# A change to a kernel

A Trainium2 kernel in Tile. Each change is traced through the code before it is run; then its result is given, and at the end why.

## The inputs

The reference program's inputs, by name, type and shape:

~~~text
x: float32 [3125, 256]
src: int32 [53125]
dst: int32 [53125]
L0_gnn_W1: float32 [256, 256]
L0_gnn_b1: float32 [256]
L0_gnn_W2: float32 [256, 256]
L0_gnn_b2: float32 [256]
L0_ffn_Wr: float32 [256, 8]
L0_ffn_br: float32 [8]
L0_ffn_ln_g: float32 [8, 256]
L0_ffn_ln_b: float32 [8, 256]
L0_ffn_W1: float32 [8, 256, 1024]
L0_ffn_b1: float32 [8, 1024]
L0_ffn_W2: float32 [8, 1024, 256]
L0_ffn_b2: float32 [8, 256]
L1_gnn_W: float32 [8, 256, 32]
L1_gnn_a: float32 [8, 160]
L1_ffn_gate_w: float32 [256, 16]
L1_ffn_gate_b: float32 [16]
L1_ffn_w1: float32 [16, 256, 512]
L1_ffn_b1: float32 [16, 512]
L1_ffn_w2: float32 [16, 512, 256]
L1_ffn_b2: float32 [16, 256]
L1_ffn_gamma: float32 [256]
L1_ffn_beta: float32 [256]
~~~

## The kernel

This version passes the check below. Parts that the changes do not touch are left out, as marked.

~~~python
from contextlib import ExitStack
import concourse.bass as bass
import concourse.tile as tile
from concourse import mybir
from concourse._compat import with_exitstack
F32 = mybir.dt.float32
BF16 = mybir.dt.bfloat16
F16 = mybir.dt.float16
I32 = mybir.dt.int32
AF = mybir.ActivationFunctionType
OP = mybir.AluOpType
AX = mybir.AxisListType
PSUM = bass.MemoryType.PSUM
DRAM = bass.MemoryType.DRAM
# ... lines 15 to 17 left out
N = 3125
D = 256
P = 125
NB = N // P
# ... lines 22 to 25 left out
HEADS = 8
HD = D // HEADS
ZW = D + 1
HW = D + HEADS
TG = T // 4
T2 = 464
NP = T2 // 2
# ... lines 33 to 35 left out
US = 256
@with_exitstack
def kernel_body(
# ... lines 39 to 56 left out
    f1_wr: bass.AP,
    f1_br: bass.AP,
    f1_w1: bass.AP,
    f1_b1: bass.AP,
    f1_w2: bass.AP,
    f1_b2: bass.AP,
# ... lines 63 to 65 left out
):
    nc = tc.nc
    V = nc.vector
    const = ctx.enter_context(tc.tile_pool(name="const", bufs=1))
    dram = ctx.enter_context(tc.tile_pool(name="dram", bufs=1, space=DRAM))
    small = ctx.enter_context(tc.tile_pool(name="small", bufs=4))
    srci = const.tile([P, EC], I32)
    nc.sync.dma_start(srci, src.rearrange("(p c) -> p c", c=EC))
    dsti = const.tile([P, EC], I32)
# ... lines 75 to 81 left out
    V.tensor_scalar(ident, diff, 0.0, None, op0=OP.is_equal)
    identb = const.tile([128, 128], BF16)
    V.tensor_scalar(identb, diff, 0.0, None, op0=OP.is_equal)
    row = const.tile([128, T2], F32)
    nc.gpsimd.iota(row, pattern=[[1, T2]], base=0, channel_multiplier=0,
                   allow_small_or_imprecise_dtypes=True)
    pcol = const.tile([128, 1], F32)
    nc.gpsimd.iota(pcol, pattern=[[0, 1]], base=0, channel_multiplier=1,
                   allow_small_or_imprecise_dtypes=True)
    minus_row = const.tile([128, 1], F32)
    V.tensor_scalar(minus_row, pcol, -1.0, -1.0, op0=OP.mult, op1=OP.add)
# ... lines 93 to 101 left out
    def layernorm(o, i, on_act=False):
        stats = small.tile([P, NB, 6], F32, name="stats", bufs=1)
        mv = small.tile([P, NB, 2], F32, name="mv", bufs=1)
        for b in range(NB):
            V.bn_stats(stats[:, b], i[:, b])
            V.bn_aggr(mv[:, b], stats[:, b])
        sd = small.tile([P, NB], F32, name="sd", bufs=1)
        nc.scalar.activation(sd, mv[:, :, 1], AF.Sqrt, bias=eps_t[:P])
        rs = small.tile([P, NB], F32, name="rs", bufs=1)
        V.reciprocal(rs, sd)
        if on_act:
            off = small.tile([P, NB], F32, name="off", bufs=1)
            V.scalar_tensor_tensor(off, mv[:, :, 0], -1.0, rs, op0=OP.mult, op1=OP.mult)
            for b in range(NB):
                nc.scalar.activation(o[:, b], i[:, b], AF.Identity, bias=off[:, b:b + 1],
                                     scale=rs[:, b:b + 1])
            return
        for b in range(NB):
            V.tensor_scalar(o[:, b], i[:, b], mv[:, b, 0:1], rs[:, b:b + 1],
                            op0=OP.subtract, op1=OP.mult)
    def transposed(psum, o, i):
# ... lines 123 to 125 left out
        nc.scalar.copy(o, pt)
    loc = const.tile([TE, T], F32)
    didx = const.tile([TE, T], I32)
    blk = const.tile([1, T], I32)
# ... lines 130 to 132 left out
    didx2 = const.tile([TE, T2], I32)
    loc2 = const.tile([TE, T2], F32)
    blk2 = const.tile([1, NP], I32)
    loc_dram = dram.tile([T2, TE], F16)
    pen_dram = dram.tile([T2, TE], BF16)
# ... lines 138 to 140 left out
    def gnn0_nodes(table):
        with tc.tile_pool(name="g0d", bufs=1) as dpool, \
                tc.tile_pool(name="g0dw", bufs=2) as work, \
                tc.tile_pool(name="g0dps", bufs=2, space=PSUM) as psum:
# ... lines 145 to 149 left out
            xn = dpool.tile([P, NB, D], F32)
            layernorm(xn, xa, on_act=True)
            nc.gpsimd.tensor_add(xa, xa, bias[:, None, :].to_broadcast([P, NB, D]))
# ... lines 153 to 155 left out
            for b in range(NB):
                xt = work.tile([128, 2, P], F32)
                transposed(psum, xt, xn[:, b])
# ... lines 159 to 161 left out
                both = own_z[b % 5]
                nc.scalar.copy(both[:, :2 * D], py)
                nc.sync.dma_start(table[b * P:(b + 1) * P, :], both[:, D:])
                nc.gpsimd.tensor_add(xa[:, b], xa[:, b], both[:, :D])
    table0 = dram.tile([N, ZW], F32)
    with tc.tile_pool(name="order", bufs=1) as pool, \
            tc.tile_pool(name="orderw", bufs=8) as work, \
            tc.tile_pool(name="order_ps", bufs=1, space=PSUM) as psum:
        iota = pool.tile([P, T], F16)
        V.tensor_copy(iota, row[:P, :T])
        srcf = pool.tile([P, EC], F32)
        V.tensor_copy(srcf, srci)
        quo_i = pool.tile([P, EC], I32)
        V.tensor_scalar(quo_i, srcf, 1.0 / P, None, op0=OP.mult)
# ... lines 176 to 178 left out
        V.scalar_tensor_tensor(rest, quo, -float(P), srcf, op0=OP.mult, op1=OP.add)
        neg = pool.tile([P, EC], F32)
        V.tensor_scalar(neg, rest, 0.0, None, op0=OP.is_lt)
        V.tensor_sub(quo, quo, neg)
        V.scalar_tensor_tensor(rest, neg, float(P), rest, op0=OP.mult, op1=OP.add)
        part_i = pool.tile([P, EC], I32)
        V.tensor_single_scalar(part_i, dsti, 9, op=OP.arith_shift_right)
        val = pool.tile([P, 2, EC], F32)
        V.tensor_scalar(rest, rest, 8.0, 8.0, op0=OP.mult, op1=OP.add)
        V.tensor_add(val[:, 0], rest, part_i)
        V.tensor_single_scalar(part_i, dsti, 511, op=OP.bitwise_and)
# ... lines 190 to 193 left out
        for k in range(NB):
            V.tensor_scalar(inb[:, k], quo, float(k), None, op0=OP.is_equal)
# ... lines 196 to 203 left out
        before = pool.tile([P, P], F32)
# ... lines 205 to 208 left out
        nc.tensor.matmul(p_before, before, per, start=True, stop=True)
# ... lines 210 to 213 left out
        tiles_i = pool.tile([128, NB], I32)
        V.tensor_copy(total, p_total)
        V.tensor_scalar(tiles_i, total, float(TE - 1), None, op0=OP.add)
        V.tensor_single_scalar(tiles_i, tiles_i, 7, op=OP.arith_shift_right)
# ... lines 218 to 220 left out
        V.tensor_tensor_scan(ends, tiles_f, tiles_f, 0.0, op0=OP.add, op1=OP.max)
        begin = pool.tile([P, NB], F32)
        V.tensor_sub(begin, ends[:P], tiles_f[:P])
        V.tensor_scalar(begin, begin, float(TE), -1.0, op0=OP.mult, op1=OP.add)
# ... lines 225 to 228 left out
        col_i = pool.tile([NB, 1], I32)
        V.tensor_scalar(col_i, p_col, float(TE - 1), None, op0=OP.add)
        V.tensor_single_scalar(col_i, col_i, 7, op=OP.arith_shift_right)
# ... lines 232 to 234 left out
        V.tensor_scalar(upto, diff[:NB, :NB], 0.0, None, op0=OP.is_ge)
# ... lines 236 to 240 left out
        V.tensor_scalar(past, row[:NB - 1, :T], ends_c[:NB - 1], None, op0=OP.is_ge)
# ... lines 242 to 251 left out
        for k in range(NB):
            V.scalar_tensor_tensor(cnt[:, k], cnt[:, k], begin[:, k:k + 1], inb[:, k],
                                   op0=OP.add, op1=OP.mult)
            nc.tensor.matmul(p_pos, ident[:P, :P], cnt[:, k], start=(k == 0), stop=(k == NB - 1))
        pos_i = pool.tile([P, EC], I32)
        V.tensor_copy(pos_i, p_pos)
        in_tile_i = pool.tile([P, EC], I32)
# ... lines 259 to 261 left out
        V.tensor_single_scalar(pos_i, pos_i, 7, op=OP.arith_shift_right)
# ... lines 263 to 266 left out
        for c in range(EC):
            here = work.tile([P, 2, TE], F16)
            V.tensor_scalar(here[:, 0], iota[:, :TE], in_tile[:, c:c + 1],
                            val[:, 0, c:c + 1], op0=OP.is_equal, op1=OP.mult)
# ... lines 271 to 275 left out
        code_i = pool.tile([TE, T], I32)
        V.tensor_copy(code_i, p_val[0])
        loc_i = pool.tile([TE, T], I32)
        V.tensor_single_scalar(loc_i, code_i, 3, op=OP.arith_shift_right)
        V.tensor_scalar(loc, loc_i, -1.0, None, op0=OP.add)
        V.tensor_single_scalar(code_i, code_i, 7, op=OP.bitwise_and)
        V.scalar_tensor_tensor(didx, code_i, 512.0, p_val[1], op0=OP.mult, op1=OP.add)
    def block_of(t):
        return nc.values_load(blk[0:1, t:t + 1], engines=[DVE], min_val=0, max_val=NB - 1,
                              skip_runtime_bounds_check_because="a sum of NB - 1 comparisons")
    def sources(pool, t0, g):
        s = pool.tile([TE, g, P], F32, name="s")
        V.tensor_tensor(s, loc[:, t0:t0 + g, None].to_broadcast([TE, g, P]),
                        row[:, None, :P].to_broadcast([TE, g, P]), op=OP.is_equal)
# ... lines 290 to 292 left out
    def gather(o, table, idx):
        nc.gpsimd.indirect_dma_start(
            out=o, out_offset=None, in_=table,
            in_offset=bass.IndirectOffsetOnAxis(ap=idx, axis=0))
    def whole(pool, o, i, shape, name):
        a = pool.tile(shape, I32, name=f"{name}a")
        V.tensor_copy(a, i)
        c = pool.tile(shape, I32, name=f"{name}c")
        V.tensor_single_scalar(c, a, TE - 1, op=OP.bitwise_and)
        V.tensor_single_scalar(a, a, 7, op=OP.arith_shift_right)
        V.tensor_copy(o[0], a)
        V.tensor_copy(o[1], c)
    def sort(pool, work, psum):
# ... lines 306 to 310 left out
        V.tensor_scalar(not_before, diff, 0.0, -1.0, op0=OP.is_le, op1=OP.mult)
        upto = pool.tile([TE, TE], F16, name="upto")
        V.tensor_scalar(upto, diff, 0.0, None, op0=OP.is_ge)
# ... lines 314 to 316 left out
        V.tensor_scalar(ident1, diff, 0.0, None, op0=OP.is_equal)
# ... lines 318 to 321 left out
        V.tensor_scalar(minus_loc, loc, -1.0, None, op0=OP.mult)
        iota = pool.tile([TE, T2], F16, name="iota16")
        V.tensor_copy(iota, row)
        target = pool.tile([TE, T], F32, name="target")
        V.tensor_scalar(target, didx, -float(N // 2), None, op0=OP.add)
        nowhere = pool.tile([TE, T], F32, name="nowhere")
        V.tensor_scalar(nowhere, loc, 0.0, float(TE * 512), op0=OP.is_lt, op1=OP.mult)
        same = [pool.tile([TG, T], F16, name=f"same{q}") for q in range(4)]
        prior = [pool.tile([TG, T], F16, name=f"prior{q}") for q in range(4)]
        for q in range(4):
            at = small.tile([TG, 1], F32, name="at", bufs=2)
            V.tensor_scalar(at, pcol[:TG], float(q * TG), None, op0=OP.add)
            V.tensor_scalar(same[q], blk_row[:TG], blk_col[:, q:q + 1], None, op0=OP.is_equal)
            V.scalar_tensor_tensor(prior[q], row[:TG, :T], at, same[q], op0=OP.is_gt, op1=OP.mult)
        def flags(t0):
            s = work.tile([TE, G, P], F16, name="s16")
            V.tensor_tensor(s, loc[:, t0:t0 + G, None].to_broadcast([TE, G, P]),
                            row[:, None, :P].to_broadcast([TE, G, P]), op=OP.is_equal)
# ... lines 340 to 350 left out
        pairs_i = pool.tile([128, NB], I32, name="pairs_i")
        V.tensor_scalar(pairs_i, total, float(2 * TE - 1), None, op0=OP.add)
        V.tensor_single_scalar(pairs_i, pairs_i, 8, op=OP.arith_shift_right)
# ... lines 354 to 356 left out
        V.tensor_tensor_scan(begin, pairs, pairs, 0.0, op0=OP.add, op1=OP.max)
        V.tensor_sub(begin, begin, pairs)
        V.tensor_scalar(begin, begin, float(2 * TE), None, op0=OP.mult)
        mine = pool.tile([TG, 4, NB], F16, name="mine")
        V.tensor_tensor(mine, blk_col[:, :, None].to_broadcast([TG, 4, NB]),
                        row[:TG, None, :NB].to_broadcast([TG, 4, NB]), op=OP.is_equal)
        at_begin = pool.tile([TG, 4, NB], F32, name="at_begin")
        V.tensor_mul(at_begin, mine, begin[:TG, None, :].to_broadcast([TG, 4, NB]))
# ... lines 365 to 367 left out
        for q in range(4):
# ... lines 369 to 374 left out
            V.tensor_scalar(deg, p_all, 1.0, None, op0=OP.mult)
# ... lines 376 to 388 left out
        def known():
# ... lines 390 to 396 left out
            own = upto_n[:, P - 1:P]
# ... lines 398 to 404 left out
            V.tensor_scalar(none, start, own, float(TE * 512), op0=OP.is_ge, op1=OP.mult)
# ... lines 406 to 421 left out
            V.tensor_scalar(tile_b, from_b, 1.0 / TE, None, op0=OP.mult)
            past = pool.tile([NB, T2], F16, name="past2")
            V.tensor_scalar(past, row[:NB], tile_b, None, op0=OP.is_ge)
# ... lines 425 to 430 left out
            V.tensor_add(end_b, from_b, own)
            is_b = pool.tile([NB, T2], F32, name="is_b")
            V.tensor_scalar(is_b, blkr[:NB], pcol[:NB], end_b, op0=OP.is_equal, op1=OP.mult)
# ... lines 434 to 441 left out
            V.tensor_tensor(valid, place, p_end, op=OP.is_lt)
# ... lines 443 to 446 left out
            V.tensor_scalar(pen, pen, 0.0, -BIG, op0=OP.is_gt, op1=OP.mult)
# ... lines 448 to 456 left out
            V.tensor_tensor_scan(in_block, before, keep, 0.0, op0=OP.add, op1=OP.mult)
# ... lines 458 to 465 left out
            V.scalar_tensor_tensor(on, before, 0.0, valid, op0=OP.is_equal, op1=OP.mult)
            V.tensor_mul(in_block, in_block, valid)
            V.scalar_tensor_tensor(loc2, on, float(P + 1), in_block, op0=OP.mult, op1=OP.max)
            V.scalar_tensor_tensor(blkr, blkr, float(P), in_block, op0=OP.mult, op1=OP.add)
# ... lines 470 to 478 left out
            for i, e in enumerate((0, TE - 1)):
                V.tensor_copy(edge_row[:, i], ident[:, e:e + 1].to_broadcast([TE, HEADS]))
# ... lines 481 to 485 left out
            for g in range(4):
                cols_g = slice(g * (T2 // 4), (g + 1) * (T2 // 4))
                for a, o, dt in ((in_block, loc_dram, F16), (pen, pen_dram, BF16)):
                    p_t = psum.tile([T2 // 4, TE], F32, name="p_misc")
                    nc.tensor.transpose(p_t, a[:, cols_g], ident)
                    rows = work.tile([T2 // 4, TE], dt, name=f"rows_{o.name}")
                    nc.scalar.copy(rows, p_t)
                    nc.sync.dma_start(o[cols_g], rows)
                yield
        def placed(t0, n):
            p_place = psum.tile([TE, n, 2], F32, name="p_place")
            for t1 in range(t0, t0 + n, G):
                s = work.tile([TE, G, P], F16, name="s_act")
                for j in range(G):
                    nc.scalar.activation(s[:, j], row[:, :P], AF.Abs,
                                         bias=minus_loc[:, t1 + j:t1 + j + 1])
                nc.scalar.activation(s, s, AF.Relu, scale=-1.0, bias=one)
                for h in range(0, G, 4):
# ... lines 504 to 507 left out
                    nc.scalar.copy(st, p_st)
                    p_like = psum.tile([TE, 4, TE], F32, name="p_like")
                    nc.tensor.matmul(p_like, ident1,
                                     not_before[:, None, :].to_broadcast([TE, 4, TE]),
# ... lines 512 to 516 left out
                    nc.scalar.activation(like, p_like, AF.Relu)
# ... lines 518 to 525 left out
            V.tensor_scalar(pos, p_place[:, :, 0], float(TE), None, op0=OP.mult)
# ... lines 527 to 533 left out
        def put(t0, n, parts):
            for t1 in range(t0, t0 + n, G):
                i = t1 - t0
                here = work.tile([TE, G, TE], F16, name="here2")
                V.tensor_tensor(here, parts[:, 1, i:i + G, None].to_broadcast([TE, G, TE]),
                                row[:, None, :TE].to_broadcast([TE, G, TE]), op=OP.is_equal)
                for j in range(G):
                    t = t1 + j
                    there = work.tile([TE, T2], F16, name="there2", bufs=6)
                    V.tensor_scalar(there, iota, parts[:, 0, i + j:i + j + 1],
                                    target[:, t:t + 1], op0=OP.is_equal, op1=OP.mult)
# ... lines 545 to 548 left out
        before = iter(())
        for t0 in range(0, T, B):
# ... lines 551 to 555 left out
            before = put(t0, B, parts)
        for _ in before:
            yield
        V.tensor_scalar(didx2, p_target, float(N // 2), None, op0=OP.add)
    def gnn0():
        with tc.tile_pool(name="g0", bufs=1) as pool, tc.tile_pool(name="g0w", bufs=3) as work, \
                tc.tile_pool(name="so", bufs=1) as so_pool, tc.tile_pool(name="sow", bufs=3) as so_work:
            acc = pool.tile([P, NB * ZW], F32)
            V.memset(acc, 0.0)
            G = 8
            with tc.tile_pool(name="g0ps", bufs=3, space=PSUM) as psum, \
                    tc.tile_pool(name="sops", bufs=1, space=PSUM) as so_psum:
# ... lines 568 to 570 left out
                for t0 in range(0, T, G):
                    s = sources(work, t0, G)
                    for j in range(G):
                        t = t0 + j
                        gz = work.tile([TE, ZW], F32, bufs=2 * G)
                        gather(gz, table0, didx[:, t:t + 1])
                        part = psum.tile([P, ZW], F32)
                        nc.tensor.matmul(part, s[:, j], gz, start=True, stop=True)
                        to_acc = acc[:, bass.ds(block_of(t) * ZW, ZW)]
# ... lines 580 to 586 left out
            accv = acc.rearrange("p (b f) -> p b f", f=ZW)
# ... lines 588 to 590 left out
            for b in range(NB):
                V.scalar_tensor_tensor(xa[:, b], accv[:, b, :D], rc[:, b:b + 1], xa[:, b],
                                       op0=OP.mult, op1=OP.add)
    def gnn1():
        table = dram.tile([N, HW], F32, name="table1")
        apart = dram.tile([NP, HW], F32, name="apart")
        tops = dram.tile([2, HEADS, NP], F32, name="tops")
        with tc.tile_pool(name="g1", bufs=1) as pool:
            acc = pool.tile([P, NB * HW], F32)
            nc.gpsimd.memset(acc, 0.0)
# ... lines 601 to 608 left out
            with tc.tile_pool(name="g1d", bufs=1) as dpool, \
                    tc.tile_pool(name="g1dw", bufs=3) as work, \
                    tc.tile_pool(name="g1dps", bufs=2, space=PSUM) as psum:
# ... lines 612 to 614 left out
                V.tensor_scalar(head, pcol, 32.0, None, op0=OP.is_ge)
                for edge in (64.0, 96.0):
                    V.scalar_tensor_tensor(head, pcol, edge, head, op0=OP.is_ge, op1=OP.add)
                V.tensor_scalar(a_col[:, 1], a_col[:, 1], -0.5, None, op0=OP.mult)
                for k in range(2):
                    for i in range(TC // 2):
                        V.tensor_scalar(to_head[:, i, k, 32 * i:32 * i + HEADS], row[:, :HEADS],
# ... lines 622 to 629 left out
                V.tensor_scalar(half5, a[:, 4 * D:], 0.5, None, op0=OP.mult)
# ... lines 631 to 636 left out
                xn = dpool.tile([P, NB, D], F32)
                layernorm(xn, xa)
                tail = dpool.tile([P, NB, 2 * HEADS], F32)
                for b in range(NB):
                    xt = work.tile([128, 2, P], F32)
                    transposed(psum, xt, xn[:, b])
# ... lines 643 to 645 left out
                    nc.scalar.copy(hp[:, b, :D], ph[:, :D])
# ... lines 647 to 655 left out
                for lo, hi in ((0, 112), (112, P)):
                    nc.sync.dma_start(tview[lo:hi, :, :D], hp[lo:hi, :, :D])
                    nc.sync.dma_start(tview[lo:hi, :, D:], tail[lo:hi, :, HEADS:])
            with tc.tile_pool(name="g1g", bufs=3) as gpool, \
                    tc.tile_pool(name="g1w", bufs=2) as work, \
                    tc.tile_pool(name="g1u", bufs=6) as upool, \
                    tc.tile_pool(name="g1pg", bufs=1, space=PSUM) as ps_g, \
                    tc.tile_pool(name="g1pt", bufs=2, space=PSUM) as ps_t, \
                    tc.tile_pool(name="g1ps", bufs=1, space=PSUM) as ps_s, \
                    tc.tile_pool(name="g1pp", bufs=2, space=PSUM) as ps_p:
                def block(i, engine):
                    return nc.values_load(blk2[0:1, i:i + 1], engines=[engine], min_val=0,
                                          max_val=NB - 1,
                                          skip_runtime_bounds_check_because="a sum of flags")
                PC = TC // 2
                def scores(c):
                    t0 = c * TC
                    gd = gpool.tile([TE, TC, HW], F32, name="gd")
                    for j in range(TC):
                        gather(gd[:, j], table, didx2[:, t0 + j:t0 + j + 1])
# ... lines 676 to 685 left out
                    nc.scalar.activation(st, st, AF.Relu, scale=-1.0, bias=one[:P])
# ... lines 687 to 689 left out
                    for i in range(PC):
# ... lines 691 to 714 left out
                        uses.append(f)
# ... lines 716 to 733 left out
                    nc.scalar.copy(top_of[0][:, c:c + 1], mx[:, 0:1])
                    nc.scalar.copy(top_of[1][:, c:c + 1], mx[:, n - 1:n])
                    return gd, al
                def sums(c, gd, al):
# ... lines 738 to 742 left out
                    V.tensor_tensor(s, loc2[:, t0:t0 + TC, None].to_broadcast([TE, TC, P + 1]),
                                    row[:, None, 1:P + 2].to_broadcast([TE, TC, P + 1]),
                                    op=OP.is_equal)
                    v = work.tile([TE, TC, HW], F32, name="v")
                    nc.scalar.copy(
                        v[:, :, D:].rearrange("e (i j) h -> e i j h", j=2),
                        p_ex.rearrange("e j (i r) -> e i j r", r=32)[:, :, :, :HEADS])
                    for i in range(PC):
                        V.tensor_mul(
                            v[:, 2 * i:2 * i + 2, :D].rearrange("e t (h d) -> e t h d", d=HD),
                            gd[:, 2 * i:2 * i + 2, :D].rearrange("e t (h d) -> e t h d", d=HD),
                            v[:, 2 * i:2 * i + 2, D:, None].to_broadcast([TE, 2, HEADS, HD]))
# ... lines 755 to 759 left out
                        to_acc = acc[:, bass.ds(block(pair, DVE) * HW, HW)]
                        V.tensor_add(to_acc, to_acc, part[:P])
                        on = upool.tile([128, HW], F32, name="on", bufs=3)
                        nc.scalar.copy(on[96:P + 1], part[96:])
# ... lines 764 to 766 left out
                for c in range(T2 // TC):
                    this = scores(c)
                    if last is not None:
                        sums(c - 1, *last)
                    last = this
                sums(T2 // TC - 1, *last)
            with tc.tile_pool(name="g1j", bufs=1) as jpool, \
                    tc.tile_pool(name="g1jw", bufs=3) as work, \
                    tc.tile_pool(name="g1jp", bufs=2, space=PSUM) as psum:
                for i in range(2):
                    for r in range(4):
                        nc.sync.dma_start(tops[i].rearrange("h (c r) -> h c r", r=4)[:, :, r],
                                          top_of[i][32 * r:32 * r + HEADS])
                own = jpool.tile([HEADS, 2, NP], F32)
                nc.sync.dma_start(own, tops.rearrange("i h n -> h i n"))
                fix = jpool.tile([128, 2, HW], F32)
                nc.gpsimd.memset(fix, 0.0)
                nc.sync.dma_start(fix[:, 0], apart[:128])
                nc.sync.dma_start(fix[:NP - 128, 1], apart[128:])
                off = jpool.tile([HEADS, NP], F32)
                V.tensor_scalar(off, alone_row, -1.0, BIG, op0=OP.add, op1=OP.mult)
                f = jpool.tile([HEADS, NP], F32)
                V.tensor_tensor_scan(f, off, own[:, 1], -BIG, op0=OP.add, op1=OP.max)
                m = jpool.tile([HEADS, NP], F32)
                V.memset(m[:, 0:1], -BIG)
                V.tensor_tensor(m[:, 1:], own[:, 0, 1:], f[:, :NP - 1], op=OP.max)
                more = jpool.tile([HEADS, NP], F32)
                V.memset(more[:, NP - 1:], -BIG)
                V.tensor_mul(more[:, :NP - 1], alone_row[:, :NP - 1], on_row[:, 1:])
                V.tensor_scalar(more[:, :NP - 1], more[:, :NP - 1], -1.0, BIG, op0=OP.add,
                                op1=OP.mult)
                V.tensor_tensor_scan(backwards(m, 0, NP - 1), backwards(more, 0, NP - 1),
                                     backwards(m, 0, NP - 1), -BIG, op0=OP.add, op1=OP.max)
                both = jpool.tile([HEADS, 2, NP], F32)
                V.tensor_sub(both[:, 0], own[:, 0], m)
                V.memset(both[:, 1, 0:1], 0.0)
                V.tensor_sub(both[:, 1, 1:], f[:, :NP - 1], m[:, 1:])
                V.tensor_scalar_min(both, both, 0.0)
                nc.scalar.activation(both, both, AF.Exp)
                V.tensor_mul(both[:, 0], both[:, 0], on_row)
                head_of = jpool.tile([HEADS, NP], F32)
                V.memset(head_of[:, 0:1], 0.0)
                V.tensor_mul(head_of[:, 1:], alone_row[:, :NP - 1], on_row[:, 1:])
                V.tensor_sub(head_of[:, 1:], on_row[:, 1:], head_of[:, 1:])
                V.tensor_scalar(both[:, 1], both[:, 1], -1.0, None, op0=OP.add)
                V.tensor_mul(both[:, 1], both[:, 1], head_of)
                scale = jpool.tile([128, 2, 2, HEADS], F32)
                V.memset(scale, 0.0)
                rhs = jpool.tile([128, 2, HW + HEADS], F32)
                hot = jpool.tile([128, 2, N], F32)
                number = jpool.tile([128, N], F32)
                nc.gpsimd.iota(number, pattern=[[1, N]], base=1, channel_multiplier=0,
                               allow_small_or_imprecise_dtypes=True)
                for g in range(2):
                    n = min(128, NP - g * 128)
                    for i in range(2):
                        ps = psum.tile([128, HEADS], F32, name="ps")
                        nc.tensor.transpose(ps[:n], both[:, i, g * 128:g * 128 + n],
                                            ident[:HEADS, :HEADS])
                        V.tensor_copy(scale[:n, g, i], ps[:n])
                    V.tensor_mul(rhs[:, g, :D].rearrange("q (h d) -> q h d", d=HD),
                                 fix[:, g, :D].rearrange("q (h d) -> q h d", d=HD),
                                 scale[:, g, 0, :, None].to_broadcast([128, HEADS, HD]))
                    V.tensor_mul(rhs[:, g, D:HW], fix[:, g, D:], scale[:, g, 0])
                    V.tensor_copy(rhs[:, g, HW:], scale[:, g, 1])
                    V.tensor_scalar(hot[:, g], number, goes_on[:, g:g + 1], None, op0=OP.is_equal)
                accv = acc.rearrange("p (b f) -> p b f", f=HW)
                xav = xa.rearrange("p b (h d) -> p b h d", d=HD)
                for b in range(NB):
                    pf = psum.tile([P, HW + HEADS], F32, name="pf")
                    for g in range(2):
                        nc.tensor.matmul(pf, hot[:, g, b * P:(b + 1) * P], rhs[:, g],
                                         start=(g == 0), stop=(g == 1))
                    keep = work.tile([P, HEADS], F32, name="keep")
                    V.tensor_scalar(keep, pf[:, HW:], 1.0, None, op0=OP.add)
                    num = work.tile([P, HW], F32, name="num")
                    V.tensor_mul(num[:, :D].rearrange("p (h d) -> p h d", d=HD),
                                 accv[:, b, :D].rearrange("p (h d) -> p h d", d=HD),
                                 keep[:, :, None].to_broadcast([P, HEADS, HD]))
                    V.tensor_mul(num[:, D:], accv[:, b, D:], keep)
                    V.tensor_add(num, num, pf[:, :HW])
                    V.tensor_scalar_add(keep, num[:, D:], 1e-16)
                    V.reciprocal(keep, keep)
                    V.tensor_mul(num[:, :D].rearrange("p (h d) -> p h d", d=HD),
                                 num[:, :D].rearrange("p (h d) -> p h d", d=HD),
# ... lines 852 to 858 stand in the diff
    V.memset(onesb, 1.0)
    def top2(pool, logits, n):
        shape = [P, NB, n]
        iota = row[:P, None, :n].to_broadcast(shape)
        gate = pool.tile(shape, F32, name="gate")
        hot = [pool.tile(shape, F32, name=f"hot{i}") for i in range(2)]
        best = [pool.tile([P, NB], F32, name=f"best{i}") for i in range(2)]
        cand = pool.tile(shape, F32, name="cand")
        first = pool.tile([P, NB], F32, name="first")
        rest = pool.tile(shape, F32, name="rest")
        cur = logits
        for i in range(2):
            V.tensor_reduce(best[i], cur, AX.X, OP.max)
            V.tensor_tensor(cand, cur, best[i][:, :, None].to_broadcast(shape), op=OP.not_equal)
            V.scalar_tensor_tensor(cand, cand, 1000.0, iota, op0=OP.mult, op1=OP.add)
            V.tensor_reduce(first, cand, AX.X, OP.min)
            V.tensor_tensor(hot[i], iota, first[:, :, None].to_broadcast(shape), op=OP.is_equal)
            if i == 0:
                V.scalar_tensor_tensor(rest, hot[0], -BIG, logits, op0=OP.mult, op1=OP.add)
                cur = rest
        e2 = pool.tile([P, NB], F32, name="e2")
        V.tensor_sub(e2, best[1], best[0])
        nc.scalar.activation(e2, e2, AF.Exp)
        w1 = pool.tile([P, NB], F32, name="w1")
        V.tensor_scalar_add(w1, e2, 1.0)
        V.reciprocal(w1, w1)
        V.tensor_mul(e2, e2, w1)
        V.tensor_mul(gate, hot[0], w1[:, :, None].to_broadcast(shape))
        V.tensor_mul(rest, hot[1], e2[:, :, None].to_broadcast(shape))
        V.tensor_add(gate, gate, rest)
        return gate, hot
    def places(pool, psum, hot, n, units):
        both = pool.tile([P, n, NB], BF16, name="both")
        V.tensor_add(both, hot[0].rearrange("p b e -> p e b"), hot[1].rearrange("p b e -> p e b"))
        flat = both.rearrange("p e b -> p (e b)")
        p_pre = psum.tile([P, n * NB], F32, name="p_pre")
        nc.tensor.matmul(p_pre, beforeb, flat, start=True, stop=True)
        p_tot = psum.tile([128, n * NB], F32, name="p_tot")
        nc.tensor.matmul(p_tot, onesb, flat, start=True, stop=True)
        tot = pool.tile([128, n * NB], F32, name="tot")
        V.tensor_copy(tot, p_tot)
        run = pool.tile([128, n * NB], F32, name="run")
        V.tensor_tensor_scan(run, tot, tot, 0.0, op0=OP.add, op1=OP.max)
        last = run.rearrange("p (e b) -> p e b", b=NB)[:, :, NB - 1]
        prior = pool.tile([128, n], F32, name="prior")
        V.memset(prior[:, 0:1], 0.0)
        V.tensor_copy(prior[:, 1:], last[:, :n - 1])
        cnt = pool.tile([128, n], F32, name="cnt")
        V.tensor_sub(cnt, last, prior)
        need_i = pool.tile([128, n], I32, name="need_i")
        V.tensor_scalar(need_i, cnt, float(US - 1), None, op0=OP.add)
        V.tensor_single_scalar(need_i, need_i, US.bit_length() - 1, op=OP.arith_shift_right)
        need = pool.tile([128, n], F32, name="need")
        V.tensor_copy(need, need_i)
        ends = pool.tile([128, n], F32, name="uends")
        V.tensor_tensor_scan(ends, need, need, 0.0, op0=OP.add, op1=OP.max)
        begin = pool.tile([128, n], F32, name="ubegin")
        V.tensor_sub(begin, ends, need)
        V.scalar_tensor_tensor(begin, begin, float(US), prior, op0=OP.mult, op1=OP.subtract)
        V.tensor_sub(run, run, tot)
        place = pool.tile([P, n, NB], F32, name="place")
        pflat = place.rearrange("p e b -> p (e b)")
        V.tensor_add(pflat, run[:P], p_pre)
        V.tensor_add(place, place, begin[:P, :, None].to_broadcast([P, n, NB]))
        uexp = pool.tile([128, units], F32, name="uexp")
        V.memset(uexp, 0.0)
        for k in range(n - 1):
            V.scalar_tensor_tensor(uexp, row[:, :units], ends[:, k:k + 1], uexp,
                                   op0=OP.is_ge, op1=OP.add)
        uexp_i = pool.tile([1, units], I32, name="uexp_i")
        V.tensor_copy(uexp_i, uexp[0:1])
        flags = pool.tile([128, units, n], F32, name="flags")
        V.tensor_tensor(flags, uexp[:, :, None].to_broadcast([128, units, n]),
                        row[:, None, :n].to_broadcast([128, units, n]), op=OP.is_equal)
        tiles = units * (US // 128)
        p_ids = psum.tile([128, 2, tiles], F32, name="p_ids")
        for i in range(2):
            at = pool.tile([P, NB, n], F32, name="at")
            V.tensor_mul(at, hot[i], place.rearrange("p e b -> p b e"))
            pos = pool.tile([P, NB], F32, name="pos")
            V.tensor_reduce(pos, at, AX.X, OP.add)
            hi_i = pool.tile([P, NB], I32, name="hi_i")
            lo_i = pool.tile([P, NB], I32, name="lo_i")
            V.tensor_copy(hi_i, pos)
            V.tensor_single_scalar(lo_i, hi_i, 127, op=OP.bitwise_and)
            V.tensor_single_scalar(hi_i, hi_i, 7, op=OP.arith_shift_right)
            lo = pool.tile([P, NB], F32, name="lo")
            hi = pool.tile([P, NB], F32, name="hi")
            V.tensor_copy(lo, lo_i)
            V.tensor_copy(hi, hi_i)
            slot = pool.tile([P, NB, 128], BF16, name="slot")
            V.tensor_tensor(slot, row[:P, None, :128].to_broadcast([P, NB, 128]),
                            lo[:, :, None].to_broadcast([P, NB, 128]), op=OP.is_equal)
            val = pool.tile([P, 2, NB, tiles], BF16, name="val")
            V.tensor_tensor(val[:, 0], row[:P, None, :tiles].to_broadcast([P, NB, tiles]),
# ... lines 954 to 992 stand in the diff
                b2t = rpool.tile([n, D], F32)
# ... lines 994 to 1008 stand in the diff
                uexp_i = pool.tile(list(uexp_i0.shape), I32, name="uexp_i")
                V.tensor_copy(uexp_i, uexp_i0)
                oh = pool.tile(list(flags.shape), F32, name="oh")
                V.tensor_copy(oh, flags)
                b1u = pool.tile([128, units, nf], F32)
                pick = rpool.tile([128, units, n], F32, name="pick")
                for f in range(nf):
                    V.tensor_mul(pick, oh, b1t[:, None, :, f].to_broadcast([128, units, n]))
                    V.tensor_reduce(b1u[:, :, f], pick, AX.X, OP.add)
                if lng is not None:
                    lnu = pool.tile([128, 2, 2, units], F32)
                    for i in range(2):
                        for k in range(2):
                            V.tensor_mul(pick, oh,
                                         lnt[:, i, None, :, k].to_broadcast([128, units, n]))
                            V.tensor_reduce(lnu[:, i, k], pick, AX.X, OP.add)
# ... lines 1025 to 1041 stand in the diff
                                       skip_runtime_bounds_check_because="a sum of n - 1 flags")
                    w1t = work.tile([128, 2, hidden], F32)
                    nc.sync.dma_start(w1t, w1[bass.ds(e, 1)].rearrange(
                        "o (k p) f -> p (o k) f", p=128))
                    w2t = work.tile([128, nf, D], F32)
                    nc.sync.dma_start(w2t, w2[bass.ds(e, 1)].rearrange(
# ... lines 1048 to 1054 stand in the diff
                            nc.tensor.transpose(pt[:, k, i * 128:(i + 1) * 128],
                                                xg[:, i, k * 128:(k + 1) * 128], ident)
                    xe = xwork.tile([128, 2, US], F32)
                    if lng is not None:
                        for k in range(2):
                            V.tensor_scalar(xe[:, k], pt[:, k], lnu[:, 0, k, u:u + 1],
                                            lnu[:, 1, k, u:u + 1], op0=OP.mult, op1=OP.add)
                    else:
                        V.tensor_copy(xe, pt)
                    gall = xwork.tile([128, NT, n], F32)
                    V.tensor_mul(gall, xg[:, :, D:],
                                 oh[:, u, None, :].to_broadcast([128, NT, n]))
                    gu = xwork.tile([128, NT], F32)
                    V.tensor_reduce(gu, gall, AX.X, OP.add)
                    ht = work.tile([128, nf, US], F32)
                    for f in range(nf):
                        ph = psum3.tile([128, US], F32)
                        for k in range(2):
                            nc.tensor.matmul(ph, w1t[:, k, f * 128:(f + 1) * 128], xe[:, k],
                                             start=(k == 0), stop=(k == 1))
                        nc.scalar.activation(ht[:, f], ph, act, bias=b1u[:, u, f:f + 1])
                    for i in range(NT):
                        py = psum3.tile([128, D], F32)
                        for f in range(nf):
                            nc.tensor.matmul(py, ht[:, f, i * 128:(i + 1) * 128], w2t[:, f],
                                             start=(f == 0), stop=(f == nf - 1))
# ... lines 1081 to 1106 stand in the diff
            V.tensor_mul(xl, xl, gam[:, None, :].to_broadcast([P, NB, D]))
            V.tensor_add(xa, xa, bet[:, None, :].to_broadcast([P, NB, D]))
            V.tensor_add(xa, xa, xl)
    gnn0()
    ffn0()
    gnn1()
    ffn1()
    nc.sync.dma_start(out.rearrange("(b p) d -> p b d", p=P), xa)
def _laid_out(inputs):
    import numpy as np
    a = {name: np.asarray(v) for name, v in inputs.items()}
    flat = {
        "x": a["x"],
        "src": a["src"],
        "dst": a["dst"],
        "g0_w": np.concatenate([a["L0_gnn_W1"].T, a["L0_gnn_W2"].T], axis=1),
        "g0_b1": a["L0_gnn_b1"],
        "g0_b2": a["L0_gnn_b2"],
        "f0_wr": a["L0_ffn_Wr"],
        "f0_br": a["L0_ffn_br"],
        "f0_g": a["L0_ffn_ln_g"].reshape(8, 2, 128).transpose(2, 0, 1),
        "f0_b": a["L0_ffn_ln_b"].reshape(8, 2, 128).transpose(2, 0, 1),
        "f0_w1": a["L0_ffn_W1"],
        "f0_b1": a["L0_ffn_b1"].reshape(8, 8, 128).transpose(2, 0, 1),
        "f0_w2": a["L0_ffn_W2"],
        "f0_b2": a["L0_ffn_b2"],
        "g1_w": a["L1_gnn_W"].transpose(1, 0, 2).reshape(D, D),
        "g1_a": a["L1_gnn_a"].reshape(HEADS, 5, HD).transpose(1, 0, 2).reshape(5 * D),
        "f1_wr": a["L1_ffn_gate_w"],
        "f1_br": a["L1_ffn_gate_b"],
        "f1_w1": a["L1_ffn_w1"],
        "f1_b1": a["L1_ffn_b1"].reshape(16, 4, 128).transpose(2, 0, 1),
        "f1_w2": a["L1_ffn_w2"],
        "f1_b2": a["L1_ffn_b2"],
        "f1_gamma": a["L1_ffn_gamma"],
        "f1_beta": a["L1_ffn_beta"],
    }
    return {name: np.ascontiguousarray(v) for name, v in flat.items()}
def kernel(**inputs):
    import concourse.bacc as bacc
    from concourse.bass_utils import run_bass_kernel_spmd
    nc = bacc.Bacc("TRN2", target_bir_lowering=False, num_devices=1)
    arrays, args = {}, []
    for name, v in _laid_out(inputs).items():
        arrays[f"in_{name}"] = v
        args.append(nc.dram_tensor(f"in_{name}", v.shape, mybir.dt.from_np(v.dtype),
                                   kind="ExternalInput").ap())
    args.append(nc.dram_tensor("out_0", (N, D), F32, kind="ExternalOutput").ap())
    with tile.TileContext(nc) as tc:
        kernel_body(tc, *args)
    r = run_bass_kernel_spmd(nc, [arrays], core_ids=[0])
    return r.results[0]["out_0"]
~~~

## The check

Each version is built for the chip and then run in the instruction-level simulator with its race detector on. The run must end, and the outputs must be finite and agree with the reference within bounds. A version can fail by a data race, a semaphore race, a deadlock, NaN or inf, wrong values, a read of memory that it has not written, or a refusal by the build. The simulator fills memory that was never written with NaN and refuses most reads of bytes that still belong to an earlier tile. Tile gives a tile its slot at its first write; tiles of one tag take their slots in the order in which the code first writes them, while other ready work may be reordered; a deadlock over slots is found when the kernel is built.

## Change 1, to the kernel above

~~~diff
--- before.py
+++ after.py
@@ -852,7 +852,7 @@
                                  keep[:, :, None].to_broadcast([P, HEADS, HD]))
                     nc.gpsimd.tensor_add(xa[:, b], xa[:, b], num[:, :D])
     spare = const.tile([128, 1], F32)
-    V.tensor_scalar(spare, pcol, float(N + P), None, op0=OP.add)
+    V.tensor_scalar(spare, pcol, float(N + 1), None, op0=OP.add)
     beforeb = const.tile([P, P], BF16)
     V.tensor_scalar(beforeb, diff[:P, :P], 0.0, None, op0=OP.is_gt)
     onesb = const.tile([P, 128], BF16)
@@ -954,39 +954,55 @@
                             hi[:, :, None].to_broadcast([P, NB, tiles]), op=OP.is_equal)
             V.tensor_scalar(val[:, 1], val[:, 0], pcol[:P], None, op0=OP.mult)
             V.tensor_mul(val[:, 0], val[:, 0],
-                         row[:P, 1:NB + 1, None].to_broadcast([P, NB, tiles]))
+                         row[:P, 1 + 32 * i:NB + 1 + 32 * i, None].to_broadcast([P, NB, tiles]))
             for b in range(NB):
                 nc.tensor.matmul(p_ids, slot[:, b], val[:, :, b],
                                  start=(i == 0 and b == 0), stop=(i == 1 and b == NB - 1))
         ids = pool.tile([128, 2, tiles], F32, name="ids")
         V.tensor_copy(ids, p_ids)
+        second = pool.tile([128, tiles], F32, name="second")
+        V.tensor_scalar(second, ids[:, 0], 31.5, None, op0=OP.is_ge)
+        V.scalar_tensor_tensor(ids[:, 0], second, -32.0, ids[:, 0], op0=OP.mult, op1=OP.add)
         unused = pool.tile([128, tiles], F32, name="unused")
-        V.tensor_scalar(unused, ids[:, 0], 0.5, spare, op0=OP.is_lt, op1=OP.mult)
-        V.scalar_tensor_tensor(ids[:, 0], ids[:, 0], float(P), ids[:, 1],
+        V.tensor_scalar(unused, ids[:, 0], 0.5, None, op0=OP.is_lt)
+        V.scalar_tensor_tensor(ids[:, 0], ids[:, 1], float(NB), ids[:, 0],
                                op0=OP.mult, op1=OP.add)
-        idx = pool.tile([128, tiles], I32, name="idx")
-        V.scalar_tensor_tensor(idx, ids[:, 0], -float(P), unused, op0=OP.add, op1=OP.add)
+        V.scalar_tensor_tensor(ids[:, 0], unused, spare, ids[:, 0], op0=OP.mult, op1=OP.add)
+        idx = pool.tile([128, 2, tiles], I32, name="idx")
+        V.tensor_scalar(idx[:, 0], ids[:, 0], -1.0, None, op0=OP.add)
+        own = pool.tile([128, tiles], F32, name="own")
+        V.tensor_scalar(own, row[:, :tiles], 128.0, float(N - 1), op0=OP.mult, op1=OP.add)
+        V.tensor_mul(own, own, unused)
+        V.scalar_tensor_tensor(own, second, float(N), own, op0=OP.mult, op1=OP.add)
+        V.tensor_tensor(idx[:, 1], ids[:, 0], own, op=OP.add)
         return idx, uexp_i, flags
     def moe(acc, xin, xexp, n, hidden, wr, br, w1, b1, w2, b2, act, lng=None, lnb=None):
         nf = hidden // 128
         units = (2 * N + n * (US - 1)) // US
+        NT = US // 128
         xtab = dram.tile([N + 128, D + n], F32, name=f"xtab{n}")
-        sums = dram.tile([N + 128, D], F32, name=f"sums{n}")
-        with tc.tile_pool(name="moe", bufs=1) as pool:
+        sums = dram.tile([2 * N + units * US, D], F32, name=f"sums{n}")
+        xtab_v = xtab[:N].rearrange("(p b) f -> p b f", b=NB)
+        halves = ((0, 112), (112, P))
+        with tc.tile_pool(name="moe", bufs=1) as pool, \
+                tc.tile_pool(name="moew", bufs=2) as work, \
+                tc.tile_pool(name="moex", bufs=3) as xwork:
             b1t = pool.tile([128, n, nf], F32)
             nc.sync.dma_start(b1t, b1)
             if lng is not None:
                 lnt = pool.tile([128, 2, n, 2], F32)
                 nc.sync.dma_start(lnt[:, 0], lng)
                 nc.sync.dma_start(lnt[:, 1], lnb)
+            zero = pool.tile([128, D + n], F32)
+            nc.gpsimd.memset(zero, 0.0)
+            nc.sync.dma_start(xtab[N:], zero)
+            for b in range(0, NB, 5):
+                for lo, hi in halves:
+                    nc.sync.dma_start(xtab_v[lo:hi, b:b + 5, :D], xexp[lo:hi, b:b + 5])
             with tc.tile_pool(name="moer", bufs=1) as rpool, \
-                    tc.tile_pool(name="moerw", bufs=2) as work, \
+                    tc.tile_pool(name="moerw", bufs=2) as rwork, \
                     tc.tile_pool(name="moerp", bufs=2, space=PSUM) as psum, \
                     tc.tile_pool(name="moerp1", bufs=1, space=PSUM) as psum1:
-                zero = rpool.tile([128, D + n], F32)
-                nc.gpsimd.memset(zero, 0.0)
-                nc.sync.dma_start(xtab[N:], zero)
-                nc.sync.dma_start(sums[N:], zero[:, :D])
                 wrt = rpool.tile([128, 2, n], F32)
                 nc.sync.dma_start(wrt, wr.rearrange("(k p) e -> p k e", p=128))
                 brt = spread(rpool, "brt", br, n)
@@ -994,15 +1010,15 @@
                 nc.sync.dma_start(b2t, b2)
                 logits = rpool.tile([P, NB, n], F32)
                 for b in range(NB):
-                    xr = work.tile([128, 2, P], F32)
+                    xr = rwork.tile([128, 2, P], F32)
                     transposed(psum, xr, xin[:, b])
                     pl = psum.tile([P, n], F32, name="pl")
                     for k in range(2):
                         nc.tensor.matmul(pl, xr[:, k], wrt[:, k], start=(k == 0), stop=(k == 1))
                     V.tensor_add(logits[:, b], pl, brt)
                 gate, hot = top2(rpool, logits, n)
-                V.tensor_copy(xexp[:, :, D:], gate)
-                nc.sync.dma_start(xtab[:N].rearrange("(b p) f -> p b f", p=P), xexp)
+                for lo, hi in halves:
+                    nc.sync.dma_start(xtab_v[lo:hi, :, D:], gate[lo:hi])
                 idx0, uexp_i0, flags = places(rpool, psum1, hot, n, units)
                 idx = pool.tile(list(idx0.shape), I32, name="idx")
                 V.tensor_copy(idx, idx0)
@@ -1025,17 +1041,16 @@
                 for b in range(NB):
                     pg = psum.tile([n, P], F32, name="pl")
                     nc.tensor.transpose(pg, gate[:, b], ident[:P, :P])
-                    gt = work.tile([n, P], F32)
+                    gt = rwork.tile([n, P], F32)
                     nc.scalar.copy(gt, pg)
                     pb = psum.tile([P, D], F32, name="pt")
                     nc.tensor.matmul(pb, gt, b2t, start=True, stop=True)
-                    V.tensor_add(acc[:, b], acc[:, b], pb)
-                nc.sync.dma_start(sums[:N].rearrange("(b p) f -> p b f", p=P), acc)
-            NT = US // 128
-            with tc.tile_pool(name="moew", bufs=2) as work, \
-                    tc.tile_pool(name="moex", bufs=3) as xwork, \
-                    tc.tile_pool(name="moeps", bufs=2, space=PSUM) as psum, \
+                    gb = rwork.tile([P, D], F32)
+                    nc.scalar.copy(gb, pb)
+                    nc.gpsimd.tensor_add(acc[:, b], acc[:, b], gb)
+            with tc.tile_pool(name="moeps", bufs=2, space=PSUM) as psum, \
                     tc.tile_pool(name="moeps3", bufs=3, space=PSUM) as psum3:
+                puts = []
                 for u in range(units):
                     e = nc.values_load(uexp_i[0:1, u:u + 1], engines=[SP], min_val=0,
                                        max_val=n - 1,
@@ -1048,7 +1063,7 @@
                         "o (f p) d -> p (o f) d", p=128))
                     xg = xwork.tile([128, NT, D + n], F32)
                     for i in range(NT):
-                        gather(xg[:, i], xtab, idx[:, u * NT + i:u * NT + i + 1])
+                        gather(xg[:, i], xtab, idx[:, 0, u * NT + i:u * NT + i + 1])
                     pt = psum.tile([128, 2, US], F32)
                     for i in range(NT):
                         for k in range(2):
@@ -1081,26 +1096,39 @@
                         yv = xwork.tile([128, D], F32)
                         V.tensor_scalar(yv, py, gu[:, i:i + 1], None, op0=OP.mult)
                         t = u * NT + i
-                        nc.gpsimd.indirect_dma_start(
+                        put = nc.gpsimd.indirect_dma_start(
                             out=sums, out_offset=bass.IndirectOffsetOnAxis(
-                                ap=idx[:, t:t + 1], axis=0),
-                            in_=yv, in_offset=None, compute_op=OP.add)
-        nc.sync.dma_start(acc, sums[:N].rearrange("(b p) f -> p b f", p=P))
+                                ap=idx[:, 1, t:t + 1], axis=0),
+                            in_=yv, in_offset=None).ins
+                        tc.declare_no_dep(put, group=f"puts{n}", reason="rows of their own")
+                        tc.add_to_no_dep_group(f"puts{n}", put)
+                        puts.append(put)
+            both = [sums[i * N:(i + 1) * N].rearrange("(p b) d -> p b d", b=NB) for i in range(2)]
+            with tc.tile_pool(name="moey", bufs=2) as ypool:
+                for b in range(0, NB, 5):
+                    y = ypool.tile([P, 2, 5, D], F32)
+                    for i in range(2):
+                        for lo, hi in halves:
+                            got = nc.sync.dma_start(y[lo:hi, i], both[i][lo:hi, b:b + 5]).ins
+                            for put in puts:
+                                tc.add_manual_dep(got, put.name, mybir.DependencyInfo(
+                                    mybir.DependencyClass.Sync, mybir.DependencyReason.DATA),
+                                    reason="every put's rows")
+                    V.tensor_add(acc[:, b:b + 5], acc[:, b:b + 5], y[:, 0])
+                    V.tensor_add(acc[:, b:b + 5], acc[:, b:b + 5], y[:, 1])
     def ffn0():
         with tc.tile_pool(name="f0", bufs=1) as pool:
             xl = pool.tile([P, NB, D], F32)
             layernorm(xl, xa)
-            xn = pool.tile([P, NB, D + 8], F32)
-            layernorm(xn[:, :, :D], xl)
+            xn = pool.tile([P, NB, D], F32)
+            layernorm(xn, xl)
             moe(xa, xl, xn, 8, 1024, f0_wr, f0_br, f0_w1, f0_b1, f0_w2, f0_b2, AF.Gelu,
                 f0_g, f0_b)
     def ffn1():
         with tc.tile_pool(name="f1", bufs=1) as pool:
             xl = pool.tile([P, NB, D], F32)
             layernorm(xl, xa)
-            xe = pool.tile([P, NB, D + 16], F32)
-            nc.scalar.copy(xe[:, :, :D], xl)
-            moe(xl, xl, xe, 16, 512, f1_wr, f1_br, f1_w1, f1_b1, f1_w2, f1_b2, AF.Relu)
+            moe(xl, xl, xl, 16, 512, f1_wr, f1_br, f1_w1, f1_b1, f1_w2, f1_b2, AF.Relu)
             gam = spread(pool, "gam", f1_gamma, D)
             bet = spread(pool, "bet", f1_beta, D)
             layernorm(xl, xl)
~~~

### Trace

1. Hunks in order.
- `spare`: `pcol + N + 1` instead of `pcol + N + P`.
- `places`: the block code gains `32 * i`. New tiles `second` and `own`. `idx` becomes [128, 2, tiles], with the gather row in `idx[:, 0]` and the scatter row in `idx[:, 1]`.
- `moe` head: `sums` has 2N + units·US rows and is no longer initialised. `xtab` rows are `(p b)`. Pools `moew` and `moex` now enclose `moer`. `zero` moves to `pool`. The `xtab[:, :D]` store comes early.
- Router: `rwork` replaces `work`, and `gate` goes by DMA straight into `xtab_v[..., D:]`.
- b2 term: `pb` → `gb` on ScalarE, then a GpSimd add into `acc`. The `sums` seed is removed.
- The gather uses `idx[:, 0]`.
- The scatter is plain and sits in a no-dep group. Pool `moey` reads back with `add_manual_dep`.
- `ffn0` and `ffn1`: `xn` narrows, `xe` is removed, and `xl` is passed three times.

2. Sizes. For n=8, units = (6250 + 2040)//256 = 32, tiles = 64, nf = 8. For n=16, units = (6250 + 4080)//256 = 40, tiles = 80, nf = 4. The `row` slice for i=1 is 33:58, inside T2 = 464. Codes 1..25 and 33..57 and `pcol` ≤ 124 are exact in BF16. `p_ids` keeps its shape and flags.

3. Index arithmetic. Each slot holds one (node, choice), because the top-2 experts differ.
- First choice, p=0, b=0: code 1, `second` = 0, ids0 = 0·25 + 1 = 1. `idx0` = 0 and `idx1` = 1.
- Middle, p=60, b=10, second choice: code 43 → 11, ids0 = 1511. `idx0` = 1510 = 60·25 + 10, matching `xtab_v`. `idx1` = 1511 + 3125 = 4636.
- Unused slot q, tile t: ids0 = q + 3126, so `idx0` = N + q, a zeroed row. `idx1` = q + N + 1 + 128t + N − 1 = 2N + q + 128t. The largest is 2N + units·256 − 1, the last row of `sums`.

4. Is the scatter row the row that the readback expects? `both[i]` views `sums[i*N:(i+1)*N]` as `(p b)`, so node (p, b) is read at row i·N + 25p + b. The line `V.tensor_tensor(idx[:, 1], ids[:, 0], own, op=OP.add)` uses `ids[:, 0]`. The `-1.0` went only into `idx[:, 0]`, so `ids[:, 0]` still holds 25p + b + 1. For a used slot `own` = `second`·N, because the `N - 1` term is multiplied by `unused` = 0. Used slots therefore land one row too high.
- First choices fill rows 1..N and second choices fill rows N+1..2N.
- Node (124, 24), first choice, goes to row 3125, which `both[1]` reads as node 0's second choice.
- Node (124, 24), second choice, goes to row 6250 = 2N, outside both views.
- Row 0 gets no put at all. The old seed `nc.sync.dma_start(sums[:N]..., acc)` is gone, so nothing writes it.

The first readback (b=0, i=0, half 0:112) reads row 0 into `y[0, 0, 0]`. That row holds the simulator's NaN fill, and `V.tensor_add(acc[:, 0:5], acc[:, 0:5], y[:, 0])` carries it into `xa` for node 0 in `ffn0`. This holds for any input and any schedule.

5. Does row 2N get two writers? An unused slot with q=0, t=0 also maps to 2N. Slot 0 of tile 0 is position 0, which belongs to the first expert with a nonzero count, since `begin` is 0 for it. It is used, so no collision arises. All other rows are distinct, which makes `declare_no_dep` among the puts truthful and keeps indices unique within each DMA.

6. SBUF, now that `moew` and `moex` are live with `moer`. Figures are bytes per partition for ffn0.
- `xa` + `xl` + `xn`: 76,800.
- `moew`: `w1t` 8,192, `w2t` 8,192 and `ht` 8,192, times 2, gives 49,152.
- `moex`: (2,112 + 2,048 + 64 + 32 + 1,024)·3 ≈ 15,900.
- `pool`: about 4,500.
- `moer`: `slot` 6,400, `val` 6,400, the top2 tiles and `logits` about 5,200, the `places` tiles about 7,500, `pick` and `b2t` 2,100, giving about 28,000.
- `moerw`: about 5,100.

The subtotal is about 179,500, against roughly 208 KiB = 212,992, leaving about 33 KB for `const` and `small`. Of their printed tiles, `row`, the identities, `didx2`, `loc2`, `loc`, `didx` and the layernorm statistics come to roughly 11 KB. Some `const` tiles are in lines left out, so the total cannot be closed.

For ffn1, dropping `xe` saves 27 KB, `moew` is 24,576 and `moer` grows to about 42 KB, so it is smaller overall. `moey` takes 10,240·2 after `moer` closes. On the printed lines both fit. The PSUM pools keep their tags and nesting.

7. Operand legality. `gb` is in SBUF, so the GpSimd add avoids PSUM, which the Trainium skill page "PSUM — Partial Sum Buffer" forbids to that engine. `pb` has only ScalarE as its reader. The DMAs are F32 to F32 with no cast. The gate rows are 32 or 64 contiguous bytes. `scalar_tensor_tensor(ids[:, 0], unused, spare, ids[:, 0])` has every input starting at partition 0.

8. Aliasing in ffn1, where acc = xin = xexp = `xl`. The `xtab` stores of `xexp` and `transposed(psum, xr, xin[:, b])` are traced before `nc.gpsimd.tensor_add(acc[:, b], ...)`. Tile's write-after-read tracking on `xl` orders them, so the experts see the unmodified `xl`.

9. `xtab` has several writers: `zero`, ten feature stores and two gate stores. All target one DRAM pool tile and are traced before the gathers, which read the whole tile and get Tile's dependencies. The feature columns `:D` and gate columns `D:` are disjoint bytes, and together with rows N.. they cover the table.

10. Readback order. The no-dep group loosens the puts, and each `got` takes a Sync edge with every `put`. The call passes the later instruction first and the earlier one by name, which reads as `got` depending on `put`. The loop covers all 64 or 80 puts. With that direction the reads follow all the scatters. This ordering does not help row 0, which has no writer.

11. Weighing. The build has no demonstrated fault; space has some margin, though not fully summed. The races examined close at the manual edges and Tile's tracking. The certain fault is the off-by-one in `idx[:, 1]`. Every expert output is shifted by one node, and `sums` row 0 is read unwritten in the first `moey` trip of `ffn0`. `sums` is a fresh DRAM tile that was never written at that row, so the read yields the NaN fill. That NaN enters `xa`, then `layernorm` in `gnn1`, and reaches the output. It could be reported as an unwritten read instead. The forecast is failure by NaN, ahead of the wrong values that the shift also produces.

Verdict before the run: it produces NaN or inf (chance of passing: 3 in 100).

### Result

The version produced NaN or inf.

~~~text
NonfiniteError: sums8_13986 has 256 nan elements, 0.17857142857142858%
~~~

## Trying a fix

Step 4 found it. In `sums8`, the `sums` tile of `ffn0` with n=8, the 256 NaN elements are unwritten row 0, D wide. They are one row in 560, the 112 × 5 rows of the first readback. The scatter row must lose the code's 1.

~~~diff
--- before.py
+++ after.py
@@ -972,8 +972,8 @@
         V.tensor_scalar(idx[:, 0], ids[:, 0], -1.0, None, op0=OP.add)
         own = pool.tile([128, tiles], F32, name="own")
-        V.tensor_scalar(own, row[:, :tiles], 128.0, float(N - 1), op0=OP.mult, op1=OP.add)
+        V.tensor_scalar(own, row[:, :tiles], 128.0, float(N), op0=OP.mult, op1=OP.add)
         V.tensor_mul(own, own, unused)
         V.scalar_tensor_tensor(own, second, float(N), own, op0=OP.mult, op1=OP.add)
-        V.tensor_tensor(idx[:, 1], ids[:, 0], own, op=OP.add)
+        V.scalar_tensor_tensor(idx[:, 1], ids[:, 0], -1.0, own, op0=OP.add, op1=OP.add)
         return idx, uexp_i, flags
     def moe(acc, xin, xexp, n, hidden, wr, br, w1, b1, w2, b2, act, lng=None, lnb=None):
~~~

Used slots now go to 25p + b, plus N for a second choice, so rows 0 to 2N - 1 get one put each. Unused slots keep 2N + q + 128t, because the larger constant offsets the -1.0, and stay inside `sums`. No tile is added. Only one row of the first readback was NaN, which supports the manual edges. A race that the NaN hid remains the risk, but a small one. Chance of passing: 90 in 100.

The patched version passed the check.

The pass confirms that row 0 of `sums` now has a writer and that used slots match `both[i]`; the patched version was not run on a chip. The patch cures the fault and adds no ordering. It gives up no part of the change: the plain scatter, its no-dep group and the missing seed all stay. The two edited lines were not tested apart from each other.

## Why change 1 failed

The rule is the code's own arithmetic: the scatter row has to equal the row that `both[i]` reads, i·N + 25p + b, while the block code starts at 1. Before the change one `idx` served gather and scatter, and the seed of `sums[:N]` from `acc` filled every row read back. By the code a chip would be harmed too (not run): expert outputs reach the wrong node, and node 0 adds whatever row 0 held.

The trace in hindsight. Step 4 decided it, with the `-1.0` that "went only into `idx[:, 0]`". One detail in step 11 is false: the NaN "enters `xa`, then `layernorm` in `gnn1`, and reaches the output". The failing run stopped on `sums8_13986`, at a read of the size of the first readback. For the same reason step 4's claim that `V.tensor_add` carries the NaN into `xa` was not borne out by this run. Step 11's "shifted by one node" is a shift by one row of `sums`, from (p, b) to (p, b + 1) for b below 24, which is 125 nodes on in the `(b p)` order of the output. The doubt about an unwritten-read report is settled: the message is `NonfiniteError`. Step 6 could not close its total because some `const` lines are left out; the patched version built and ran, so the space fits. Step 10 inferred the direction of `add_manual_dep`; the patched version keeps those lines and passed with the race detector on.

To carry over. When a change derives a scatter row and a gather row from one offset code, compute both for the first and last node and compare them with the view that reads the table back. If the same change drops the table's initial fill, check that every row read has a writer.
